# A change to a kernel

A Trainium2 kernel in raw Bass. Each change is traced through the code before it is run; then its result is given, and at the end why.

## The inputs

From the reference program:

~~~python
kernel_name = 'mk_adaln_ffn_d1_seqx_r4_e36ea9'
~~~

The reference program's inputs, by name, type and shape:

~~~text
x: float32 [2, 1024, 256]
cond_512: float32 [2, 128]
L0_cond_W_dec: float32 [128, 7710]
L0_cond_b_dec: float32 [7710]
L0_cond_V: float32 [30, 256]
L0_ffn_w1: float32 [1024, 256]
L0_ffn_w2: float32 [256, 1024]
~~~

## The kernel

This version passes the check below. Parts that the changes do not touch are left out, as marked.

~~~python
import concourse.bass as bass
from concourse import mybir
# ... lines 3 to 8 stand in the diff
AXX = mybir.AxisListType.X
# ... lines 10 to 15 stand in the diff
BANK_RANKS = 15
LOAD_RANKS = ((0, 8), (8, 15), (15, 23), (23, 30))
def adaln_ffn(nc, x, x_tr, small, w_dec, w1_tr, w2_tr, out):
    B, S, D = x.shape
    TPB = S // P
    NT = B * TPB
    DC = D // P
    K = RANKS
    H = w1_tr.shape[2]
    HC = H // P
    HALF = H // 2
    NP = NT // 2
    NQD = NT // 4
    assert B == 2 and D == 2 * P and H == 8 * P and NT == 16
    BLOCKS = 4
# ... lines 31 to 37 stand in the diff
    ctx = ExitStack()
    with ctx:
        def sb(name, shape, dt=FP32):
            return ctx.enter_context(nc.sbuf_tensor(name, shape, dt))
        def pb(name, shape, dt=FP32):
            return ctx.enter_context(nc.psum_tensor(name, shape, dt))
        def sem(name):
# ... lines 45 to 51 stand in the diff
        h_pair = [w_dec_all[:, k * 2 * H:(k + 1) * 2 * H].rearrange("p (i h) -> p i h", i=2) for k in range(NH)]
        small_sb = sb("small_sb", [P, small.shape[1]])
        u_copies = sb("u_copies", [P, DC, K, 32])
        u_sb = sb("u_sb", [P, DC, K, B])
        u_last = sb("u_last", [P, B])
        warm = sb("warm", [P, 1])
# ... lines 58 to 75 stand in the diff
        y_q = [sb(f"y_q{k}", [P, 2, D]) for k in range(2)]
        yq_h = [sb(f"yq_h{k}", [P, 2, D], BF16) for k in range(2)]
        yq_t = sb("yq_t", [P, NP, 2, DC, P], BF16)
        y_inv = sb("y_inv", [P, AHEAD, 2])
        y_rcp = sb("y_rcp", [P, AHEAD, 2])
# ... lines 81 to 96 stand in the diff
        b_dec_last = small_sb[:, 32 + P:33 + P]
        v_sb = small_sb[:, 33 + P:33 + P + D]
        b_dec_sb = small_sb[:, 33 + P + D:].rearrange("p (a k) -> p a k", a=DC)
        ps_h = [pb(f"ps_h{k}", [P, 2, 512]) for k in range(2)]
        ps_y = pb("ps_y", [P, 2, 512])
        ps_o = pb("ps_o", [P, 512])
# ... lines 103 to 122 stand in the diff
        s_small = sem("small_loaded")
        s_wdec = [sem(f"w_dec_loaded{n}") for n in range(LOADS)]
        s_w1 = [sem(f"w1_loaded{a}") for a in range(DC)]
        s_w2 = [sem(f"w2_loaded{n}") for n in range(2)]
        s_xt = [sem(f"x_tr_loaded{n}") for n in range(4)]
        s_x = [sem(f"x_loaded{n}") for n in range(B)]
        s_warm = sem("warm_zeroed")
        s_warmh = sem("warm_h_zeroed")
# ... lines 131 to 136 stand in the diff
        s_uturn = sem("u_turned")
        s_usb = sem("u_ready")
        s_ulast = sem("u_bias_row_product")
        s_ulastc = sem("u_bias_row_ready")
        s_w1sum = sem("w1_magnitudes_summed")
        s_w2sum = sem("w2_magnitudes_summed")
        s_wtot = sem("weight_magnitudes_totalled")
# ... lines 144 to 154 stand in the diff
        y_max_ready = sem("y_max_ready")
        y_inv_ready = sem("y_inv_ready")
        y_rcp_ready = sem("y_rcp_ready")
# ... lines 158 to 163 left out
        mm1_done = sem("mm1_done")
        gelu_done = sem("gelu_done")
        pair_max_ready = sem("pair_max_ready")
        pair_inv_ready = sem("pair_inv_ready")
        pair_rcp_ready = sem("pair_rcp_ready")
        pair_c_ready = sem("pair_c_ready")
        h_max_ready = sem("h_max_ready")
        h_inv_ready = sem("h_inv_ready")
# ... lines 172 to 187 stand in the diff
        store_done = [sem(f"store_done{k}") for k in range(NO)]
        def place(n):
            return n // TPB, n % TPB
        def yqt_count(p):
            return 16 * (p // 2)
        def c1_of(n):
            p, i = n // 2, n % 2
            return c1[:, p, i:i + 1] if p < AHEAD else pair_c[:, p - AHEAD, i:i + 1]
        def c2_of(n):
            return pair_c[:, n // 2, 2 + n % 2:3 + n % 2] if n < SINGLE else c2[:, n:n + 1]
        block = ctx.enter_context(nc.Block())
        @block.sync
        def _(sp):
            def load_wdec(n):
                sp.dma_start(w_dec_all[:, starts[n]:starts[n + 1]], w_dec[:, starts[n]:starts[n + 1]]).then_inc(s_wdec[n], 16)
            def load_xt(n0, n1, done):
                sp.dma_start(x_t[:, n0:n1, :, :], x_tr[:, n0:n1, :, :]).then_inc(done, 16)
            def load_x(b, t0, t1, done):
                sp.dma_start(x_sb[:, b, t0:t1, :], x_v[:, b, t0:t1, :]).then_inc(done, 16)
            def transpose_yq(p):
                sp.wait_ge(yqh_ready, p - 1)
# ... lines 209 to 216 stand in the diff
            def store(n0, n1):
                b, t = place(n0)
                p, i = n0 // 2, n0 % 2
                sp.wait_ge(out_ready, n1)
                sp.dma_start(out_v[:, b, t:t + n1 - n0, :], o_sb[p % NO][:, i:i + n1 - n0, :]).then_inc(store_done[p % NO], 16)
            for a in range(DC):
                sp.dma_start(w1_sb[:, a, :], w1_tr[:, a, :]).then_inc(s_w1[a], 16)
# ... lines 224 to 228 left out
            for n in range(2):
                part = slice(n * HC // 2, (n + 1) * HC // 2)
                sp.dma_start(w2_sb[:, part, :], w2_tr[:, part, :]).then_inc(s_w2[n], 16)
            load_xt(4, 8, s_xt[2])
            load_xt(8, NT, s_xt[3])
            for b in range(B):
# ... lines 235 to 250 stand in the diff
            for k in range(NO):
                sp.wait_ge(store_done[k], 16 * (NP // NO + (1 if k == (NP - 1) % NO else 0)))
        @block.gpsimd
        def _(pool):
            pool.memset(warm_h[:, :], 0.0).then_inc(s_warmh, 1)
            pool.memset(ones[:, :], 1.0).then_inc(s_ones, 1)
            pool.memset(warm[:, :], 0.0).then_inc(s_warm, 1)
            pool.memset(ident[:, :], 0.0).then_inc(s_ident0, 1)
            pool.wait_ge(s_ident0, 1)
            pool.affine_select(out=ident[:, :], in_=ident[:, :], compare_op=ALU.not_equal, fill=1.0, base=0,
# ... lines 261 to 276 stand in the diff
                    pool.wait_ge(yqt_landed[p % 2], yqt_count(p - 2))
# ... lines 278 to 288 stand in the diff
            def quantise_h(n):
                if n < SINGLE:
# ... lines 291 to 329 stand in the diff
            def product_u(n):
                a, h = n // 4, n % 4 // 2
                k0, k1 = (32 * (k - h * BANK_RANKS) for k in LOAD_RANKS[n % 4])
                pe.wait_ge(s_wdec[n], 16)
                for q in range(BLOCKS):
                    last = nc.tensor.matmul(ps_u[a][32 * q:32 * q + 32, h, k0:k1], mu, w_dec_sb[n][:, q, :],
                                            start=True, stop=True)
# ... lines 337 to 346 stand in the diff
                        n = 4 * q + i
                        if q == 0 and a == 0 and i % 2 == 0:
                            pe.wait_ge(s_xt[i // 2], 16)
                        last = nc.tensor.matmul(ps_z[32 * i:32 * i + K, 0:P], u_sb[:, a, :, place(n)[0]], x_t[:, n, a, :],
                                                start=(a == 0), stop=(a == DC - 1))
                if DC - 1 in halves:
                    last.then_inc(z_done, 1)
            def product_y(p):
                pe.wait_ge(z_copied, p // 2 + 1)
                if p >= 2:
                    pe.wait_ge(yq_ready, 2 * p if p > 2 else 2)
                for i in range(2):
                    r = 32 * (2 * (p % 2) + i)
                    last = nc.tensor.matmul(y_of[p][:, i, 0:D], z_t[p // 2][r:r + K, :], v_sb[r:r + K, :], start=True, stop=True)
                last.then_inc(y_done, 1)
            def transpose_yq(n):
# ... lines 363 to 369 stand in the diff
                if n < 3:
                    pe.wait_ge(yqt_copied, n + 1)
                elif n >= 4 and n % 2 == 0:
                    pe.wait_ge(yqt_landed[p % 2], yqt_count(p))
                if n == 1:
                    pe.wait_ge(yq_ready, 4)
                if n >= 2:
                    pe.wait_ge(gelu_done, n - 1)
                for half in range(2):
                    for c in range(DC):
# ... lines 380 to 417 stand in the diff
            product_ulast()
            keep_warm(7)
            product_u(0)
            keep_warm(2)
            product_u(1)
# ... lines 423 to 429 stand in the diff
            keep_warm(3)
            pe.wait_ge(s_s1, 1)
# ... lines 432 to 438 left out
            product_y(0)
            product_y(1)
# ... lines 441 to 446 left out
            for a in range(DC):
                pe.wait_ge(s_w1q[a], 1)
            product_1(0)
# ... lines 450 to 492 stand in the diff
                elif p >= 2:
                    act.wait_ge(yqt_done, p)
                for i in range(2):
                    if p < AHEAD:
                        act.wait_ge(y_rcp_ready, 2 * p + 1 + (i if p == 0 else 1))
                    else:
                        act.wait_ge(pair_rcp_ready, p - AHEAD + 1)
                    scale = y_rcp[:, p, i:i + 1] if p < AHEAD else pair_rcp[:, p - AHEAD, i:i + 1]
                    nc.scalar.activation(y_q[p % 2][:, i, :], y_of[p][:, i, 0:D], ACT.Copy,
                                         bias=MAGIC, scale=scale).then_inc(yq_ready, 1)
            def gelu(n):
                act.wait_ge(mm1_done, n + 1)
                if n < 2 * AHEAD:
                    act.wait_ge(c1_ready, n // 2 + 1)
                else:
                    act.wait_ge(pair_c_ready, n // 2 - AHEAD + 1)
                if n >= 2 * NH:
# ... lines 510 to 521 stand in the diff
            act.wait_ge(s_w1[0], 16)
            magnitudes(w1_sb[:, 0, :], w1_sum[:, 0:1], s_w1sum)
            act.wait_ge(s_s1, 2)
            for a in range(DC):
                round_w(w1_r[:, a, :], w1_sb[:, a, :], s_rcp[:, 0:1], s_w1r[a])
# ... lines 527 to 590 stand in the diff
            def turn_u(a, h):
                ranks = slice(h * BANK_RANKS, (h + 1) * BANK_RANKS)
# ... lines 593 to 595 left out
                nc.vector.tensor_tensor(u_sb[:, a, ranks, :], u_copies[:, a, ranks, 0:B],
                                        b_dec_sb[:, a, ranks].unsqueeze(2).broadcast_to([P, BANK_RANKS, B]), ALU.add).then_inc(s_usb, 1)
            def add_u_last(q):
                dve.wait_ge(z_done, q + 1)
                if q == 0:
                    dve.wait_ge(s_ulastc, 1)
                b = place(4 * q)[0]
                nc.vector.tensor_scalar(z_t[q][:, :], ps_z[:, 0:P], u_last[:, b:b + 1], None, ALU.add).then_inc(z_copied, 1)
            def y_maximum(p, i0=0, i1=2):
                dve.wait_ge(y_done, p + 1)
                nc.vector.tensor_reduce(y_max[p][:, i0:i1], y_of[p][:, i0:i1, 0:D], AXX, ALU.max,
                                        apply_absolute_value=True).then_inc(y_max_ready, i1 - i0)
            def y_scales(p, i0=0, i1=2):
                dve.wait_ge(y_max_ready, 2 * p + i1)
                nc.vector.tensor_scalar(y_inv[:, p, i0:i1], y_max[p][:, i0:i1], EPS, 1.0 / QMAX,
                                        ALU.max, ALU.mult).then_inc(y_inv_ready, i1 - i0)
                dve.wait_ge(y_inv_ready, 2 * p + i1)
                nc.vector.reciprocal(y_rcp[:, p, i0:i1], y_inv[:, p, i0:i1]).then_inc(y_rcp_ready, i1 - i0)
            def copy_yqt(n):
# ... lines 615 to 633 stand in the diff
                                        apply_absolute_value=True).then_inc(h_max_ready, 1)
            def h_scales(n):
                dve.wait_ge(h_max_ready, n - SINGLE + 1)
                nc.vector.tensor_scalar(h_inv[:, n:n + 1], h_max[:, n:n + 1], EPS, 1.0 / QMAX,
                                        ALU.max, ALU.mult).then_inc(h_inv_ready, 1)
                dve.wait_ge(h_inv_ready, n - SINGLE + 1)
                nc.vector.reciprocal(h_rcp[:, n:n + 1], h_inv[:, n:n + 1]).then_inc(h_rcp_ready, 1)
            def output(n):
                b, t = place(n)
                dve.wait_ge(mm2_done, n + 1)
                if n < SINGLE:
                    dve.wait_ge(pair_c_ready, n // 2 + 1)
                else:
                    dve.wait_ge(c2_ready, n - SINGLE + 1)
                if n == 0:
                    dve.wait_ge(s_x[0], 16)
                if n == TPB:
                    dve.wait_ge(s_x[1], 16)
                p, i = n // 2, n % 2
                if p >= NO and i == 0:
                    dve.wait_ge(store_done[p % NO], 16 * (p // NO))
                nc.vector.scalar_tensor_tensor(o_sb[p % NO][:, i, :], o_of[n], c2_of(n), x_sb[:, b, t, :],
                                               ALU.mult, ALU.add).then_inc(out_ready, 1)
# ... lines 657 to 670 stand in the diff
            add_u_last(0)
# ... lines 672 to 733 stand in the diff
    import numpy as _np
    B, S, D = x.shape
    K, H = L0_cond_V.shape[0], L0_ffn_w1.shape[0]
    DC, HC, TPB = D // P, H // P, S // P
    assert K == RANKS
    def quadrants(rows):
        a = _np.zeros((4, 32) + rows.shape[1:], rows.dtype)
        a[:, :K] = rows
        return a.reshape((P,) + rows.shape[1:])
    x_tr = x.reshape(B, P, TPB, DC, P).transpose(4, 0, 2, 3, 1).reshape(P, B * TPB, DC, P)
    small = _np.concatenate([_np.tile(cond_512.T, (1, 32 // B)), quadrants(L0_cond_W_dec[:, D * K:].T).T,
                             quadrants(L0_cond_b_dec[D * K:, None]), quadrants(L0_cond_V),
                             L0_cond_b_dec[:D * K].reshape(DC, P, K).transpose(1, 0, 2).reshape(P, -1)], axis=1)
    w = L0_cond_W_dec[:, :D * K].reshape(P, DC, 4, 32, K).transpose(0, 1, 2, 4, 3)
    w_dec = _np.concatenate([w[:, a, :, k0:k1, :].reshape(P, -1) for a in range(DC) for k0, k1 in LOAD_RANKS], axis=1)
    w1_tr = L0_ffn_w1.T.reshape(DC, P, H).transpose(1, 0, 2)
    w2_tr = L0_ffn_w2.T.reshape(HC, P, D).transpose(1, 0, 2)
    return {"x": x, "x_tr": x_tr, "small": small, "w_dec": w_dec, "w1_tr": w1_tr, "w2_tr": w2_tr}
def kernel(**inputs):
# ... lines 753 to 758 left out
    for name, a in _laid_out(**{name: _np.asarray(a) for name, a in inputs.items()}).items():
        a = _np.ascontiguousarray(a)
        arrays[f"in_{name}_dram"] = a
        args.append(nc.dram_tensor(f"in_{name}_dram", a.shape, _mybir.dt.from_np(a.dtype), kind="ExternalInput").ap())
# ... lines 763 to 766 left out
~~~

## The check

Each version is built for the chip and then run in the instruction-level simulator with its race detector on. The run must end, and the outputs must be finite and agree with the reference within bounds. A version can fail by a data race, a semaphore race, a deadlock, NaN or inf, wrong values, a read of memory that it has not written, or a refusal by the build. The simulator fills memory that was never written with NaN and refuses most reads of bytes that still belong to an earlier tile.

## Change 1, to the kernel above

~~~diff
--- before.py
+++ after.py
@@ -3,6 +3,7 @@
 from contextlib import ExitStack
 FP32 = mybir.dt.float32
 BF16 = mybir.dt.bfloat16
+FP16 = mybir.dt.float16
 I16 = mybir.dt.int16
 ALU = mybir.AluOpType
 ACT = mybir.ActivationFunctionType
@@ -10,6 +11,7 @@
 P = 128
 OFFSET = 16384.0
 MAGIC = 1.5 * 2 ** 23 + OFFSET
+H_OFFSET = 1024.0 + 128.0
 EPS = 1e-5
 QMAX = 127.0
 RANKS = 30
@@ -31,7 +33,8 @@
     BN = BANK_RANKS * 32
     LOADS = DC * len(LOAD_RANKS)
     LAG = 6
-    PAIRS, AHEAD = 5, 3
+    PAIRS, AHEAD = 7, 3
+    Y_PAIRS = NP - AHEAD
     SINGLE = 2 * PAIRS
     x_v = x.rearrange("b (p t) c -> p b t c", t=TPB)
     out_v = out.rearrange("b (p t) c -> p b t c", t=TPB)
@@ -45,7 +48,7 @@
             return ctx.enter_context(nc.semaphore(name))
         x_sb = sb("x_sb", [P, B, TPB, D])
         x_t = sb("x_t", [P, NT, DC, P])
-        NH, NQ, NB, NO = 3, 3, 3, 2
+        NH, NB, NO = 3, 4, 4
         w_dec_all = sb("w_dec_all", [P, D * K])
         starts = [sum(BLOCKS * 32 * (k1 - k0) for k0, k1 in (LOAD_RANKS * DC)[:n]) for n in range(LOADS + 1)]
         w_dec_sb = [w_dec_all[:, starts[n]:starts[n + 1]].rearrange("p (q n) -> p q n", q=BLOCKS) for n in range(LOADS)]
@@ -58,18 +61,20 @@
         warm_h = sb("warm_h", [P, 512], BF16)
         ident = sb("ident", [P, P])
         ident_h = sb("ident_h", [P, P], BF16)
+        ident_f = sb("ident_f", [P, P], FP16)
+        offsets = sb("offsets", [P, P], FP16)
         ones = sb("ones", [P, P])
         w1_sb = sb("w1_sb", [P, DC, H])
         w2_sb = sb("w2_sb", [P, HC, D])
-        w1_r = sb("w1_r", [P, DC, H])
-        w2_r = sb("w2_r", [P, HC, D])
-        w1_n = sb("w1_n", [P, DC, H], BF16)
-        w2_n = sb("w2_n", [P, HC, D], BF16)
+        w1_r = sb("w1_r", [P, DC, H], I16)
+        w2_r = sb("w2_r", [P, HC, D], I16)
         w1_t = sb("w1_t", [P, DC, H], BF16)
-        w2_t = sb("w2_t", [P, HC, D], BF16)
+        w2_t = sb("w2_t", [P, HC, D], FP16)
+        w2_off = sb("w2_off", [P, D], FP16)
         w_abs = sb("w_abs", [P, H])
         w1_sum = sb("w1_sum", [P, 2])
-        w2_sum = sb("w2_sum", [P, 2])
+        w2_sum = sb("w2_sum", [P, 3])
+        w_all = sb("w_all", [P, 2])
         s12 = sb("s12", [P, 4])
         s_rcp = sb("s_rcp", [P, 2])
         z_t = [sb(f"z_t{k}", [P, P]) for k in range(NQD)]
@@ -81,16 +86,14 @@
         c1 = sb("c1", [P, AHEAD, 2])
         pair_inv = sb("pair_inv", [P, PAIRS, 4])
         pair_rcp = sb("pair_rcp", [P, PAIRS, 4])
-        first_max = sb("first_max", [P, 4])
+        pair_max = sb("pair_max", [P, PAIRS, 4])
         pair_c = sb("pair_c", [P, PAIRS, 4])
-        h_q = [sb(f"h_q{k}", [P, H]) for k in range(NQ)]
-        hq_h = [sb(f"hq_h{k}", [P, H], BF16) for k in range(NB)]
-        hq_t = [sb(f"hq_t{k}", [P, HC, P], BF16) for k in range(LAG)]
+        hq_h = [sb(f"hq_h{k}", [P, H], FP16) for k in range(NB)]
+        hq_t = [sb(f"hq_t{k}", [P, HC, P], FP16) for k in range(LAG)]
         h_max = sb("h_max", [P, NT])
         h_inv = sb("h_inv", [P, NT])
         h_rcp = sb("h_rcp", [P, NT])
         c2 = sb("c2", [P, NT])
-        last_max = sb("last_max", [P, 2])
         o_sb = [sb(f"o_sb{k}", [P, 2, D]) for k in range(NO)]
         mu = small_sb[:, 0:32]
         w_dec_last = small_sb[:, 32:32 + P]
@@ -103,20 +106,19 @@
         ps_z = pb("ps_z", [P, 512])
         def low_half(t):
             return t.bitcast(BF16).rearrange("p (n two) -> p n two", two=2)[:, :, 0]
-        def bf16_blocks(bank, n):
-            return bank[:, 0:n * P // 2].bitcast(BF16).rearrange("p (c q) -> p c q", c=n)
+        def blocks(bank, n, dt=BF16):
+            return bank[:, 0:n * P // 2].bitcast(dt).rearrange("p (c q) -> p c q", c=n)
         yq_low = [low_half(y_q[k][:, :, :].rearrange("p t c -> p (t c)")) for k in range(2)]
-        hq_low = [low_half(h_q[k][:, :]) for k in range(NQ)]
         ps_u = [ps_y, ps_h[1]]
         ps_ulast = ps_h[0][:, 0, 0:B]
         ps_idle = ps_h[0][:, 1, :]
-        ps_sum = ps_z[:, D:D + 1]
-        ps_yqt = [bf16_blocks(ps_o, DC), bf16_blocks(ps_z, DC), bf16_blocks(ps_o, 2 * DC)]
+        ps_sum = [ps_z[:, D:D + 2], ps_y[:, 1, D + 8:D + 11]]
+        ps_off = ps_o[:, 0:D]
+        ps_yqt = [blocks(ps_o, DC), blocks(ps_z, DC), blocks(ps_o, 2 * DC)]
         y_of = [ps_h[1] if p == 1 else ps_y for p in range(NP)]
         y_max = [y_of[p][:, :, D] for p in range(AHEAD)]
-        pair_max = [first_max[:, :]] + [ps_y[:, 0, D:D + 4]] * (PAIRS - 1)
-        ps_hqt = {NT - 2: [bf16_blocks(ps_y[:, half, :], HC // 2) for half in range(2)],
-                  NT - 1: [bf16_blocks(ps_h[0][:, half, :], HC // 2) for half in range(2)]}
+        ps_hqt = {NT - 2: [blocks(ps_y[:, half, :], HC // 2, FP16) for half in range(2)],
+                  NT - 1: [blocks(ps_h[0][:, half, :], HC // 2, FP16) for half in range(2)]}
         o_of = [(ps_o, ps_z)[n % 2][:, 0:D] for n in range(NT)]
         def h_tile(n):
             return h_pair[n // 2 % NH][:, n % 2, :]
@@ -131,6 +133,8 @@
         s_ident0 = sem("ident_zeroed")
         s_ident = sem("ident_ready")
         s_identh = sem("ident_bf16_ready")
+        s_identf = sem("ident_fp16_ready")
+        s_offs = sem("offsets_ready")
         s_ones = sem("ones_ready")
         s_psz = sem("ps_z_zeroed")
         s_u = sem("u_product")
@@ -144,11 +148,12 @@
         s_s1 = sem("w1_scale_ready")
         s_s2 = sem("w2_scale_ready")
         s_w1r = [sem(f"w1_rounded{a}") for a in range(DC)]
-        s_w1n = [sem(f"w1_narrowed{a}") for a in range(DC)]
         s_w1q = [sem(f"w1_ready{a}") for a in range(DC)]
         s_w2r = [sem(f"w2_rounded{n}") for n in range(2)]
-        s_w2n = [sem(f"w2_narrowed{n}") for n in range(2)]
         s_w2q = [sem(f"w2_ready{n}") for n in range(2)]
+        s_wall = sem("weight_total_ready")
+        s_offsum = sem("w2_row_sums")
+        s_w2off = sem("w2_offsets_ready")
         z_done = sem("z_done")
         z_copied = sem("z_copied")
         y_done = sem("y_pair_done")
@@ -172,16 +177,11 @@
         h_rcp_ready = sem("h_rcp_ready")
         c2_ready = sem("c2_ready")
         hq_ready = sem("hq_ready")
-        hqh_first = sem("hq_bf16_first_half_ready")
-        hqh_second = sem("hq_bf16_second_half_ready")
         hqt_landed = [sem(f"hqt_landed{k}") for k in range(LAG)]
         mm2_done = sem("mm2_done")
         out_ready = sem("out_ready")
         hqt14_done = sem("tile14_hqt_half_done")
         hqt14_copied = [sem(f"tile14_hqt_copied{n}") for n in range(2)]
-        last_mm1 = sem("last_mm1_first_half_done")
-        last_gelu = [sem(f"last_gelu_done{n}") for n in range(2)]
-        last_max_ready = sem("last_h_half_maximum")
         last_hq = [sem(f"last_hq_ready{n}") for n in range(2)]
         last_hqt = sem("last_hqt_half_done")
         last_hqt_copied = [sem(f"last_hqt_copied{n}") for n in range(2)]
@@ -209,8 +209,7 @@
                 sp.dma_start_transpose(yq_t[:, p, :, :, :].rearrange("p t c q -> p (t c) q"),
                                        yq_h[p % 2][:, :, :].rearrange("p t c -> p (t c)")).then_inc(yqt_landed[p % 2], 16)
             def transpose_hq(n):
-                sp.wait_ge(hqh_first, n + 1)
-                sp.wait_ge(hqh_second, n + 1)
+                sp.wait_ge(hq_ready, n + 1)
                 if n >= LAG:
                     sp.wait_ge(mm2_done, n - LAG + 1)
                 sp.dma_start_transpose(hq_t[n % LAG][:, :, :], hq_h[n % NB][:, :]).then_inc(hqt_landed[n % LAG], 16)
@@ -235,16 +234,13 @@
                 load_x(b, 0, TPB, s_x[b])
             transpose_yq(AHEAD - 1)
             for p in range(PAIRS):
+                if p < Y_PAIRS:
+                    transpose_yq(p + AHEAD)
+                transpose_hq(2 * p)
+                transpose_hq(2 * p + 1)
                 if p >= LAG // 2:
                     store(2 * p - LAG, 2 * p - LAG + 2)
-                transpose_yq(p + AHEAD)
-                transpose_hq(2 * p)
-                transpose_hq(2 * p + 1)
-            for n in range(SINGLE, NT - 2):
-                if n % 2 == 0:
-                    store(n - LAG, n - LAG + 2)
-                transpose_hq(n)
-            for n in range(NT - 2 - LAG, NT - 2, 2):
+            for n in range(SINGLE - LAG, NT - 2, 2):
                 store(n, n + 2)
             store(NT - 2, NT - 1)
             store(NT - 1, NT)
@@ -261,16 +257,19 @@
                                pattern=[[-1, P]], channel_multiplier=1).then_inc(s_ident, 1)
             pool.wait_ge(s_ident, 1)
             pool.tensor_copy(ident_h[:, :], ident[:, :]).then_inc(s_identh, 1)
+            pool.tensor_copy(ident_f[:, :], ident[:, :]).then_inc(s_identf, 1)
+            pool.memset(offsets[:, :], H_OFFSET).then_inc(s_offs, 1)
             def scale_y(p):
                 pool.wait_ge(y_inv_ready, 2 * p + 2)
                 if p == 0:
                     pool.wait_ge(s_s1, 1)
                 pool.tensor_tensor(c1[:, p, :], y_inv[:, p, :], s12[:, 0:2], ALU.mult).then_inc(c1_ready, 1)
             def scale_pair(p):
+                cols = slice(0 if p < Y_PAIRS else 2, 4)
                 pool.wait_ge(pair_inv_ready, p + 1)
                 if p == 0:
                     pool.wait_ge(s_s2, 1)
-                pool.tensor_tensor(pair_c[:, p, :], pair_inv[:, p, :], s12[:, :], ALU.mult).then_inc(pair_c_ready, 1)
+                pool.tensor_tensor(pair_c[:, p, cols], pair_inv[:, p, cols], s12[:, cols], ALU.mult).then_inc(pair_c_ready, 1)
             def narrow_y(p):
                 pool.wait_ge(yq_ready, 2 * p + 2)
                 if p >= 4:
@@ -278,11 +277,14 @@
                 pool.tensor_scalar(yq_h[p % 2][:, :, :].rearrange("p t c -> p (t c)"),
                                    y_q[p % 2][:, :, :].rearrange("p t c -> p (t c)"), 1.0, -MAGIC,
                                    ALU.mult, ALU.add).then_inc(yqh_ready, 1)
+            def part_of(w, n):
+                return w[:, n * HC // 2:(n + 1) * HC // 2, :].rearrange("p t c -> p (t c)")
             def round_w2(n):
-                part = slice(n * HC // 2, (n + 1) * HC // 2)
                 pool.wait_ge(s_s2, 2)
-                pool.tensor_scalar(w2_r[:, part, :].rearrange("p t c -> p (t c)"), w2_sb[:, part, :].rearrange("p t c -> p (t c)"),
-                                   s_rcp[:, 1:2], MAGIC, ALU.mult, ALU.add).then_inc(s_w2r[n], 1)
+                pool.tensor_scalar(part_of(w2_r, n), part_of(w2_sb, n), s_rcp[:, 1:2], None, ALU.mult).then_inc(s_w2r[n], 1)
+            def clip_w2(n):
+                pool.wait_ge(s_w2r[n], 1)
+                pool.tensor_scalar(part_of(w2_t, n), part_of(w2_r, n), 1.0, -1.0, ALU.min, ALU.max).then_inc(s_w2q[n], 1)
             def scale_h(n):
                 pool.wait_ge(h_inv_ready, n - SINGLE + 1)
                 pool.tensor_tensor(c2[:, n:n + 1], h_inv[:, n:n + 1], s12[:, 2:3], ALU.mult).then_inc(c2_ready, 1)
@@ -291,39 +293,29 @@
                     pool.wait_ge(pair_rcp_ready, n // 2 + 1)
                 else:
                     pool.wait_ge(h_rcp_ready, n - SINGLE + 1)
-                if n >= NQ:
-                    pool.wait_ge(hqh_first, n - NQ + 1)
-                    pool.wait_ge(hqh_second, n - NQ + 1)
-                scale = pair_rcp[:, n // 2, 2 + n % 2:3 + n % 2] if n < SINGLE else h_rcp[:, n:n + 1]
-                pool.tensor_scalar(h_q[n % NQ][:, :], h_tile(n), scale, MAGIC, ALU.mult, ALU.add).then_inc(hq_ready, 1)
-            def narrow_h(n):
-                pool.wait_ge(hq_ready, n + 1)
                 if n >= NB:
                     pool.wait_ge(hqt_landed[(n - NB) % LAG], 16 * ((n - NB) // LAG + 1))
-                pool.tensor_scalar(hq_h[n % NB][:, HALF:], h_q[n % NQ][:, HALF:], 1.0, -MAGIC,
-                                   ALU.mult, ALU.add).then_inc(hqh_second, 1)
-            for p in range(AHEAD):
+                scale = pair_rcp[:, n // 2, 2 + n % 2:3 + n % 2] if n < SINGLE else h_rcp[:, n:n + 1]
+                pool.tensor_scalar(hq_h[n % NB][:, :], h_tile(n), scale, H_OFFSET, ALU.mult, ALU.add).then_inc(hq_ready, 1)
+            for p in range(AHEAD - 1):
                 scale_y(p)
             for n in range(2):
                 round_w2(n)
+            scale_y(AHEAD - 1)
             narrow_y(AHEAD - 1)
+            for n in range(2):
+                clip_w2(n)
             for p in range(PAIRS):
+                quantise_h(2 * p)
                 scale_pair(p)
-                quantise_h(2 * p)
-                narrow_h(2 * p)
-                narrow_y(p + AHEAD)
+                if p < Y_PAIRS:
+                    narrow_y(p + AHEAD)
                 quantise_h(2 * p + 1)
-                narrow_h(2 * p + 1)
-            for n in range(SINGLE, NT - 1):
-                quantise_h(n)
-                if n < NT - 2:
-                    narrow_h(n)
+            quantise_h(NT - 2)
+            for n in range(SINGLE, NT):
                 scale_h(n)
-            scale_h(NT - 1)
         @block.tensor
         def _(pe):
-            def transpose_half(dst, src):
-                return nc.tensor.transpose(dst, src, ident_h[:, :])
             def keep_warm(n):
                 for _ in range(n):
                     nc.tensor.matmul(ps_idle, warm_h[:, 0:P], warm_h[:, :], start=True, stop=True)
@@ -337,10 +329,15 @@
                 last.then_inc(s_u, 1)
             def product_ulast():
                 nc.tensor.matmul(ps_ulast, w_dec_last, mu[:, 0:B], start=True, stop=True).then_inc(s_ulast, 1)
-            def total(part):
+            def total(k, part):
+                nc.tensor.matmul(ps_sum[k], ones[:, :], part, start=True, stop=True).then_inc(s_wtot, 1)
+            def offset_sums():
                 for n in range(2):
-                    last = nc.tensor.matmul(ps_sum, ones[:, :], part[:, n:n + 1], start=(n == 0), stop=(n == 1))
-                last.then_inc(s_wtot, 1)
+                    pe.wait_ge(s_w2q[n], 1)
+                pe.wait_ge(s_identf, 1)
+                for t in range(HC):
+                    last = nc.tensor.matmul(ps_off, ident_f[:, :], w2_t[:, t, :], start=(t == 0), stop=(t == HC - 1))
+                last.then_inc(s_offsum, 1)
             def product_z(q, halves=range(DC)):
                 for a in halves:
                     for i in range(4):
@@ -363,7 +360,7 @@
                 pe.wait_ge(yq_ready, (1, 2, 4)[n])
                 i0, i1 = ((0, 1), (1, 2), (0, 2))[n]
                 for c in range(DC * i0, DC * i1):
-                    last = transpose_half(ps_yqt[n][:, c - DC * i0, :], yq_low[n // 2][:, c * P:(c + 1) * P])
+                    last = nc.tensor.transpose(ps_yqt[n][:, c - DC * i0, :], yq_low[n // 2][:, c * P:(c + 1) * P], ident_h[:, :])
                 last.then_inc(yqt_done, 1)
             def product_1(n):
                 k, p = n % 2, n // 2
@@ -380,38 +377,29 @@
                         last = nc.tensor.matmul(ps_h[k][:, half, :], yq_t[:, p, n % 2, c, :],
                                                 w1_t[:, c, half * HALF:(half + 1) * HALF],
                                                 start=(c == 0), stop=(c == DC - 1))
-                    if n == NT - 1 and half == 0:
-                        last.then_inc(last_mm1, 1)
                 last.then_inc(mm1_done, 1)
             def product_2(n):
                 k = n % LAG
-                if n < NT - 2:
-                    pe.wait_ge(hqt_landed[k], 16 * (n // LAG + 1))
-                for half in range(2):
-                    if n == 0:
-                        pe.wait_ge(s_w2q[half], 1)
-                    if n >= NT - 2:
-                        pe.wait_ge((hqt14_copied, last_hqt_copied)[n - NT + 2][half], 1)
+                if n == 0:
+                    pe.wait_ge(s_offs, 1)
+                    pe.wait_ge(s_w2off, 1)
                 if n == 1:
                     pe.wait_ge(z_copied, NQD)
                 if n >= 2:
                     pe.wait_ge(out_ready, n - 1)
+                nc.tensor.matmul(o_of[n], offsets[:, :], w2_off[:, :], start=True, stop=False)
+                if n < NT - 2:
+                    pe.wait_ge(hqt_landed[k], 16 * (n // LAG + 1))
                 for t in range(HC):
-                    last = nc.tensor.matmul(o_of[n], hq_t[k][:, t, :], w2_t[:, t, :], start=(t == 0), stop=(t == HC - 1))
+                    if n >= NT - 2 and t % (HC // 2) == 0:
+                        pe.wait_ge((hqt14_copied, last_hqt_copied)[n - NT + 2][t // (HC // 2)], 1)
+                    last = nc.tensor.matmul(o_of[n], hq_t[k][:, t, :], w2_t[:, t, :], start=False, stop=(t == HC - 1))
                 last.then_inc(mm2_done, 1)
-            def transpose_14(half):
-                if half == 0:
-                    pe.wait_ge(hq_ready, NT - 1)
+            def transpose_hq(n, half):
                 for t in range(HC // 2):
                     c = half * HC // 2 + t
-                    last = transpose_half(ps_hqt[NT - 2][half][:, t, :], hq_low[(NT - 2) % NQ][:, c * P:(c + 1) * P])
-                last.then_inc(hqt14_done, 1)
-            def transpose_last(half):
-                pe.wait_ge(last_hq[half], 1)
-                for t in range(HC // 2):
-                    c = half * HC // 2 + t
-                    last = transpose_half(ps_hqt[NT - 1][half][:, t, :], hq_low[(NT - 1) % NQ][:, c * P:(c + 1) * P])
-                last.then_inc(last_hqt, 1)
+                    last = nc.tensor.transpose(ps_hqt[n][half][:, t, :], hq_h[n % NB][:, c * P:(c + 1) * P], ident_f[:, :])
+                last.then_inc((hqt14_done, last_hqt)[n - NT + 2], 1)
             pe.wait_ge(s_warmh, 1)
             keep_warm(9)
             pe.wait_ge(s_small, 16)
@@ -423,7 +411,7 @@
             pe.wait_ge(s_ones, 1)
             pe.wait_ge(s_psz, 1)
             pe.wait_ge(s_w1sum, 2)
-            total(w1_sum)
+            total(0, w1_sum[:, :])
             for n in range(2, LOADS - 1):
                 keep_warm(2)
                 product_u(n)
@@ -450,43 +438,45 @@
             pe.wait_ge(yqt_copied, 2)
             pe.wait_ge(s_xt[2], 16)
             product_z(1)
+            pe.wait_ge(s_w2sum, 3)
+            total(1, w2_sum[:, :])
             transpose_yq(2)
             product_1(1)
-            pe.wait_ge(s_w2sum, 2)
-            pe.wait_ge(z_copied, 2)
-            total(w2_sum)
+            pe.wait_ge(s_s2, 1)
             product_y(2)
             product_1(2)
+            product_1(3)
             pe.wait_ge(s_xt[3], 16)
-            pe.wait_ge(s_s2, 1)
             product_z(2)
             product_y(3)
-            product_1(3)
+            product_1(4)
+            product_1(5)
+            product_y(4)
+            offset_sums()
             pe.wait_ge(z_copied, 3)
             product_z(3)
-            product_y(4)
-            for j in range(4, NT):
+            for j in range(6, NT):
                 product_1(j)
-                for n in {14: (8, 9), 15: (10, 11)}.get(j, (j - LAG,)):
-                    if n >= 0:
-                        product_2(n)
-                if j % 2 == 1 and j // 2 < PAIRS:
-                    product_y(j // 2 + AHEAD)
+                product_2(j - LAG)
+                if j % 2 == 1 and j // 2 + 2 < NP:
+                    product_y(j // 2 + 2)
+            product_2(NT - 6)
+            product_2(NT - 5)
+            pe.wait_ge(hq_ready, NT - 1)
+            for half in range(2):
+                transpose_hq(NT - 2, half)
             product_2(NT - 4)
             for half in range(2):
-                transpose_14(half)
-            for half in range(2):
-                transpose_last(half)
+                pe.wait_ge(last_hq[half], 1)
+                transpose_hq(NT - 1, half)
             for n in range(NT - 3, NT):
                 product_2(n)
         @block.scalar
         def _(act):
-            def copy_q(dst, src):
-                return nc.scalar.activation(dst, src.bitcast(I16), ACT.Copy, bias=-OFFSET)
-            def magnitudes(w_half, part, done):
-                nc.scalar.activation(w_abs[:, :], w_half, ACT.Abs, accum_out=part).then_inc(done, 1)
+            def magnitudes(w_part, part, done):
+                nc.scalar.activation(w_abs[:, 0:w_part.shape[1]], w_part, ACT.Abs, accum_out=part).then_inc(done, 1)
             def round_w(dst, src, scale, done):
-                nc.scalar.activation(dst, src, ACT.Copy, bias=MAGIC, scale=scale).then_inc(done, 1)
+                nc.scalar.activation(dst, src, ACT.Copy, scale=scale).then_inc(done, 1)
             def quantise_y(p):
                 if p >= 4:
                     act.wait_ge(yqh_ready, p - 3)
@@ -510,12 +500,6 @@
                     act.wait_ge(hq_ready, n - 2 * NH + 1)
                 nc.scalar.activation(h_tile(n), ps_h[n % 2][:, :, :].rearrange("p a n -> p (a n)"), ACT.Gelu,
                                      scale=c1_of(n)).then_inc(gelu_done, 1)
-            def narrow_h(n):
-                act.wait_ge(hq_ready, n + 1)
-                if n >= NB:
-                    act.wait_ge(hqt_landed[(n - NB) % LAG], 16 * ((n - NB) // LAG + 1))
-                nc.scalar.activation(hq_h[n % NB][:, 0:HALF], h_q[n % NQ][:, 0:HALF], ACT.Copy,
-                                     bias=-MAGIC).then_inc(hqh_first, 1)
             act.dma_start(small_sb[:, :], small).then_inc(s_small, 16)
             act.wait_ge(s_warm, 1)
             nc.scalar.activation(warm[:, :], warm[:, :], ACT.Gelu)
@@ -527,64 +511,47 @@
             act.wait_ge(s_w1sum, 2)
             act.wait_ge(s_w2[0], 16)
             magnitudes(w2_sb[:, 0:HC // 2, :].rearrange("p t c -> p (t c)"), w2_sum[:, 0:1], s_w2sum)
+            act.wait_ge(s_w2sum, 1)
+            act.wait_ge(s_w2[1], 16)
+            magnitudes(w2_sb[:, HC // 2:3 * HC // 4, :].rearrange("p t c -> p (t c)"), w2_sum[:, 1:2], s_w2sum)
             quantise_y(0)
             quantise_y(1)
-            def narrow_w2(n):
-                part = slice(n * HC // 2, (n + 1) * HC // 2)
-                act.wait_ge(s_w2r[n], 1)
-                nc.scalar.activation(w2_n[:, part, :].rearrange("p t c -> p (t c)"), w2_r[:, part, :].rearrange("p t c -> p (t c)"),
-                                     ACT.Copy, bias=-MAGIC).then_inc(s_w2n[n], 1)
             gelu(0)
             gelu(1)
             quantise_y(2)
-            gelu(2)
-            narrow_w2(0)
-            quantise_y(3)
-            gelu(3)
-            narrow_w2(1)
-            narrow_h(0)
-            narrow_h(1)
-            for p in range(2, PAIRS + 1):
-                gelu(2 * p)
-                if p + 2 < NP:
-                    quantise_y(p + 2)
-                gelu(2 * p + 1)
-                narrow_h(2 * p - 2)
-                narrow_h(2 * p - 1)
-            for n in range(SINGLE + 2, NT - 1):
+            for p in range(AHEAD, NP):
+                gelu(2 * p - 4)
+                gelu(2 * p - 3)
+                if p == AHEAD + 1:
+                    act.wait_ge(s_offsum, 1)
+                    nc.scalar.activation(w2_off[:, :], ps_off, ACT.Copy, scale=-1.0).then_inc(s_w2off, 1)
+                quantise_y(p)
+            for n in range(2 * NP - 4, NT):
                 gelu(n)
-                narrow_h(n - 2)
-            narrow_h(NT - 3)
-            for half in range(2):
-                act.wait_ge((last_mm1, mm1_done)[half], (1, NT)[half])
-                act.wait_ge(hq_ready, NT - 2 * NH)
-                nc.scalar.activation(h_tile(NT - 1)[:, half * HALF:(half + 1) * HALF], ps_h[1][:, half, :], ACT.Gelu,
-                                     scale=c1_of(NT - 1)).then_inc(last_gelu[half], 1)
             act.wait_ge(hqt14_done, 1)
             act.wait_ge(mm2_done, NT - 2 - LAG + 1)
-            copy_q(hq_t[(NT - 2) % LAG][:, 0:HC // 2, :], ps_hqt[NT - 2][0]).then_inc(hqt14_copied[0], 1)
+            nc.scalar.activation(hq_t[(NT - 2) % LAG][:, 0:HC // 2, :], ps_hqt[NT - 2][0], ACT.Copy).then_inc(hqt14_copied[0], 1)
             act.wait_ge(h_rcp_ready, NT - SINGLE)
-            act.wait_ge(hqh_second, NT - NQ)
-            nc.scalar.activation(h_q[(NT - 1) % NQ][:, HALF:], h_tile(NT - 1)[:, HALF:], ACT.Copy, bias=MAGIC,
+            act.wait_ge(hqt_landed[(NT - 1 - NB) % LAG], 16 * ((NT - 1 - NB) // LAG + 1))
+            nc.scalar.activation(hq_h[(NT - 1) % NB][:, HALF:], h_tile(NT - 1)[:, HALF:], ACT.Copy, bias=H_OFFSET,
                                  scale=h_rcp[:, NT - 1:NT]).then_inc(last_hq[1], 1)
             act.wait_ge(last_hqt, 2)
             act.wait_ge(mm2_done, NT - 1 - LAG + 1)
-            copy_q(hq_t[(NT - 1) % LAG][:, HC // 2:, :], ps_hqt[NT - 1][1]).then_inc(last_hqt_copied[1], 1)
+            nc.scalar.activation(hq_t[(NT - 1) % LAG][:, HC // 2:, :], ps_hqt[NT - 1][1], ACT.Copy).then_inc(last_hqt_copied[1], 1)
         @block.vector
         def _(dve):
             def copy_q(dst, src):
                 return nc.vector.tensor_scalar(dst, src.bitcast(I16), -OFFSET, None, ALU.add)
-            def magnitudes(w_half, part, done):
-                nc.vector.tensor_reduce(part, w_half, AXX, ALU.add, apply_absolute_value=True).then_inc(done, 1)
-            def scales(k, n, ready):
-                dve.wait_ge(s_wtot, n)
-                nc.vector.tensor_scalar(s12[:, 2 * k:2 * k + 2], ps_sum.broadcast_to([P, 2]), 1.0 / (H * D), EPS,
+            def magnitudes(w_part, part, done):
+                nc.vector.tensor_reduce(part, w_part, AXX, ALU.add, apply_absolute_value=True).then_inc(done, 1)
+            def scales(k, ready):
+                dve.wait_ge(s_wtot, k + 1)
+                nc.vector.tensor_reduce(w_all[:, k:k + 1], ps_sum[k], AXX, ALU.add).then_inc(s_wall, 1)
+                dve.wait_ge(s_wall, k + 1)
+                nc.vector.tensor_scalar(s12[:, 2 * k:2 * k + 2], w_all[:, k:k + 1].broadcast_to([P, 2]), 1.0 / (H * D), EPS,
                                         ALU.mult, ALU.max).then_inc(ready, 1)
                 dve.wait_ge(ready, 1)
                 nc.vector.reciprocal(s_rcp[:, k:k + 1], s12[:, 2 * k:2 * k + 1]).then_inc(ready, 1)
-            def narrow_w(dst, src, ready, done):
-                dve.wait_ge(ready, 1)
-                nc.vector.tensor_scalar(dst, src, -MAGIC, None, ALU.add).then_inc(done, 1)
             def clip_w(dst, src, ready, done):
                 dve.wait_ge(ready, 1)
                 nc.vector.tensor_scalar(dst, src, 1.0, -1.0, ALU.min, ALU.max).then_inc(done, 1)
@@ -615,19 +582,21 @@
                 dve.wait_ge(yqt_done, n + 1)
                 p, i0, i1 = ((0, 0, 1), (0, 1, 2), (1, 0, 2))[n]
                 copy_q(yq_t[:, p, i0:i1, :, :].rearrange("p t c q -> p (t c) q"), ps_yqt[n]).then_inc(yqt_copied, 1)
+            def pair_h_maximum(p):
+                dve.wait_ge(gelu_done, 2 * p + 2)
+                nc.vector.tensor_reduce(pair_max[:, p, 2:4], h_pair[p % NH], AXX, ALU.max,
+                                        apply_absolute_value=True).then_inc(pair_max_ready, 1)
             def pair_y_maximum(p):
                 dve.wait_ge(y_done, p + AHEAD + 1)
-                nc.vector.tensor_reduce(pair_max[p][:, 0:2], ps_y[:, :, 0:D], AXX, ALU.max,
-                                        apply_absolute_value=True).then_inc(pair_max_ready, 1)
-            def pair_h_maximum(p):
-                dve.wait_ge(gelu_done, 2 * p + 2)
-                nc.vector.tensor_reduce(pair_max[p][:, 2:4], h_pair[p % NH], AXX, ALU.max,
+                nc.vector.tensor_reduce(pair_max[:, p, 0:2], ps_y[:, :, 0:D], AXX, ALU.max,
                                         apply_absolute_value=True).then_inc(pair_max_ready, 1)
             def pair_scales(p):
-                dve.wait_ge(pair_max_ready, 2 * p + 2)
-                nc.vector.tensor_scalar(pair_inv[:, p, :], pair_max[p], EPS, 1.0 / QMAX, ALU.max, ALU.mult).then_inc(pair_inv_ready, 1)
+                cols = slice(0 if p < Y_PAIRS else 2, 4)
+                dve.wait_ge(pair_max_ready, 2 * p + 2 if p < Y_PAIRS else p + 1 + Y_PAIRS)
+                nc.vector.tensor_scalar(pair_inv[:, p, cols], pair_max[:, p, cols], EPS, 1.0 / QMAX,
+                                        ALU.max, ALU.mult).then_inc(pair_inv_ready, 1)
                 dve.wait_ge(pair_inv_ready, p + 1)
-                nc.vector.reciprocal(pair_rcp[:, p, :], pair_inv[:, p, :]).then_inc(pair_rcp_ready, 1)
+                nc.vector.reciprocal(pair_rcp[:, p, cols], pair_inv[:, p, cols]).then_inc(pair_rcp_ready, 1)
             def h_maximum(n):
                 dve.wait_ge(gelu_done, n + 1)
                 nc.vector.tensor_reduce(h_max[:, n:n + 1], h_tile(n), AXX, ALU.max,
@@ -657,14 +626,13 @@
             nc.vector.memset(ps_z[:, :], 0.0).then_inc(s_psz, 1)
             dve.wait_ge(s_w1[1], 16)
             magnitudes(w1_sb[:, 1, :], w1_sum[:, 1:2], s_w1sum)
-            scales(0, 1, s_s1)
+            scales(0, s_s1)
             dve.wait_ge(s_small, 16)
             dve.wait_ge(s_ulast, 1)
             nc.vector.tensor_scalar(u_last[:, :], ps_ulast, b_dec_last, None, ALU.add).then_inc(s_ulastc, 1)
             turn_u(0, 0)
             for a in range(DC):
-                narrow_w(w1_n[:, a, :], w1_r[:, a, :], s_w1r[a], s_w1n[a])
-                clip_w(w1_t[:, a, :], w1_n[:, a, :], s_w1n[a], s_w1q[a])
+                clip_w(w1_t[:, a, :], w1_r[:, a, :], s_w1r[a], s_w1q[a])
             turn_u(0, 1)
             turn_u(1, 0)
             turn_u(1, 1)
@@ -672,62 +640,45 @@
             for i in range(2):
                 y_maximum(0, i, i + 1)
                 y_scales(0, i, i + 1)
+            copy_yqt(0)
             y_maximum(1)
-            copy_yqt(0)
             y_scales(1)
             copy_yqt(1)
             dve.wait_ge(s_w2[1], 16)
-            magnitudes(w2_sb[:, HC // 2:, :].rearrange("p t c -> p (t c)"), w2_sum[:, 1:2], s_w2sum)
+            magnitudes(w2_sb[:, 3 * HC // 4:, :].rearrange("p t c -> p (t c)"), w2_sum[:, 2:3], s_w2sum)
             add_u_last(1)
+            scales(1, s_s2)
             copy_yqt(2)
-            scales(1, 2, s_s2)
             y_maximum(2)
             y_scales(2)
-            def clip_w2(n):
-                part = slice(n * HC // 2, (n + 1) * HC // 2)
-                clip_w(w2_t[:, part, :], w2_n[:, part, :], s_w2n[n], s_w2q[n])
             for p in range(PAIRS):
+                pair_h_maximum(p)
+                if p < Y_PAIRS:
+                    pair_y_maximum(p)
+                pair_scales(p)
+                if p < 2:
+                    add_u_last(p + 2)
                 if p >= LAG // 2:
                     output(2 * p - LAG)
                     output(2 * p - LAG + 1)
-                if p == 0:
-                    pair_h_maximum(p)
-                pair_y_maximum(p)
-                if p > 0:
-                    pair_h_maximum(p)
-                pair_scales(p)
-                if p == 0:
-                    add_u_last(2)
-                    add_u_last(3)
-                    clip_w2(0)
-                if p == 1:
-                    clip_w2(1)
-            for n in range(SINGLE, NT - 1):
-                output(n - LAG)
-                if n == NT - 2:
-                    output(n - LAG + 1)
+            for n in range(SINGLE, NT):
                 h_maximum(n)
                 h_scales(n)
-            output(SINGLE)
-            for half in range(2):
-                dve.wait_ge(last_gelu[half], 1)
-                nc.vector.tensor_reduce(last_max[:, half:half + 1], h_tile(NT - 1)[:, half * HALF:(half + 1) * HALF], AXX,
-                                        ALU.max, apply_absolute_value=True).then_inc(last_max_ready, 1)
-            dve.wait_ge(last_max_ready, 2)
-            nc.vector.tensor_tensor(h_max[:, NT - 1:NT], last_max[:, 0:1], last_max[:, 1:2], ALU.max).then_inc(h_max_ready, 1)
-            h_scales(NT - 1)
+                if n == SINGLE:
+                    output(SINGLE - LAG)
             dve.wait_ge(h_rcp_ready, NT - SINGLE)
-            dve.wait_ge(hqh_first, NT - NQ)
-            nc.vector.tensor_scalar(h_q[(NT - 1) % NQ][:, 0:HALF], h_tile(NT - 1)[:, 0:HALF], h_rcp[:, NT - 1:NT], MAGIC,
+            dve.wait_ge(hqt_landed[(NT - 1 - NB) % LAG], 16 * ((NT - 1 - NB) // LAG + 1))
+            nc.vector.tensor_scalar(hq_h[(NT - 1) % NB][:, 0:HALF], h_tile(NT - 1)[:, 0:HALF], h_rcp[:, NT - 1:NT], H_OFFSET,
                                     ALU.mult, ALU.add).then_inc(last_hq[0], 1)
+            output(SINGLE - LAG + 1)
             dve.wait_ge(hqt14_done, 2)
             dve.wait_ge(mm2_done, NT - 2 - LAG + 1)
-            copy_q(hq_t[(NT - 2) % LAG][:, HC // 2:, :], ps_hqt[NT - 2][1]).then_inc(hqt14_copied[1], 1)
-            output(SINGLE + 1)
+            nc.vector.tensor_copy(hq_t[(NT - 2) % LAG][:, HC // 2:, :], ps_hqt[NT - 2][1]).then_inc(hqt14_copied[1], 1)
+            output(SINGLE - LAG + 2)
             dve.wait_ge(last_hqt, 1)
             dve.wait_ge(mm2_done, NT - 1 - LAG + 1)
-            copy_q(hq_t[(NT - 1) % LAG][:, 0:HC // 2, :], ps_hqt[NT - 1][0]).then_inc(last_hqt_copied[0], 1)
-            for n in range(SINGLE + 2, NT):
+            nc.vector.tensor_copy(hq_t[(NT - 1) % LAG][:, 0:HC // 2, :], ps_hqt[NT - 1][0]).then_inc(last_hqt_copied[0], 1)
+            for n in range(SINGLE - LAG + 3, NT):
                 output(n)
 _OUT = (2, 1024, 256)
 def _laid_out(x, cond_512, L0_cond_W_dec, L0_cond_b_dec, L0_cond_V, L0_ffn_w1, L0_ffn_w2):
~~~

### Trace

1. Hunks in the diff's order.
- Constants: FP16, `H_OFFSET`; `PAIRS` 5 to 7, `Y_PAIRS = NP - AHEAD` = 5, `SINGLE` = 14; `LAG` stays 6.
- Buffers: `NB`, `NO` become 4; `h_q`, `w1_n`, `w2_n` go; `ident_f`, `offsets`, `w2_off`, `w_all`, `pair_max` come; `w1_r`, `w2_r` become I16; `hq_h`, `hq_t`, `w2_t` become FP16.
- PSUM: `ps_sum` becomes `ps_z[:, D:D + 2]` and `ps_y[:, 1, D + 8:D + 11]`; `ps_off` lies in `ps_o`.
- Semaphores: new `s_identf`, `s_offs`, `s_wall`, `s_offsum`, `s_w2off`; narrowing and half-tile ones go.
- SP: `transpose_hq` waits on `hq_ready`; stores come after the transposes.
- Pool: `clip_w2`, one-step `quantise_h`, conditional columns, new order.
- PE: `total(k, part)`, `offset_sums`, offset matmul in `product_2`, a new main order with `product_y(j // 2 + 2)`.
- ACT: a three-part w2 sum, `w2_off`, new loops.
- DVE: `scales` through `w_all`, clips from I16, a pair loop with outputs at the end of the body, a new tail.

2. Arithmetic. Is the offset removed exactly? `hq_h` holds q + 1152, in the fp16 binade from 1024 to 2048, where spacing is 1. `offset_sums` gives the sum over t of `w2_t[p, t, d]`, at most 8 in magnitude, and `w2_off` negates it. `offsets` times `w2_off` gives -1152 times the column sum. The largest sum, about 1279 * 1024, is below 2^24. The algebra closes. The int16 rounding mode of `w1_r` is not stated by the Trainium skill; the forecast does not need it.

3. Does `total(1, ...)` collide in `ps_y` bank 1? The earlier user is y pair 0. PE has waited `yqt_copied, 2`; copy 1 follows transpose 1, which waited `yq_ready, 2`, so `quantise_y(0)` has finished both halves. Its scale followed `y_maximum(0)`. Then `scales(1, s_s2)` reads the sums, and PE waits `s_s2, 1` before `product_y(2)` overwrites the bank. The PSUM rule on two engines in one bank and quadrant is kept here.

4. `s_w2sum` has increments from ACT and DVE, and ACT waits for 1 before rewriting `w_abs`. Can DVE's increment satisfy that wait? DVE's `magnitudes` follows `copy_yqt(1)`, which needs `transpose_yq(1)`, which needs `yq_ready` 2. That comes from `quantise_y(0)`, behind the ACT wait in ACT's stream. DVE's increment cannot come first. Closed.

5. `ps_off` in `ps_o`: `ps_yqt[2]` is there too. `product_1(2)` waits `yqt_copied, 3` before `offset_sums` in PE order. ACT reads after `s_offsum, 1`, and `product_2(0)` waits `s_w2off, 1`. `offsets` is guarded by `s_offs`, `ident_f` by `s_identf`, `w2_t` by `s_w2q[n]`. Closed.

6. Startup order. PE issues `product_y(2)`, `product_1(2)`, `product_1(3)`, `product_z(2)`, `product_y(3)`. `product_z(2)` overwrites `ps_z`, whose copy 1 is covered by `product_y(2)`'s `z_copied` 2. `product_y(3)` waits `yq_ready` 6, given by `quantise_y(2)` after gelu 0 and 1. DVE p=0 needs `gelu_done` 2 and `y_done` 4, both available, then gives `pair_rcp_ready` 1 and `z_copied` 3. ACT issues gelu 2, gelu 3, `quantise_y(3)`, giving `yq_ready` 8. `product_y(4)` runs and `y_done` is 5.

7. Pool meanwhile: `round_w2` needs `s_s2` 2, `scale_y(2)` needs `y_inv_ready` 6, `narrow_y(2)` needs `yq_ready` 6, and then come both clips. `offset_sums` proceeds. DVE p=1 needs `gelu_done` 4 and `y_done` 5, both reached; it gives `pair_rcp_ready` 2 and `z_copied` 4. ACT runs gelu 4, gelu 5, `w2_off`, `quantise_y(4)`: `yq_ready` 10.

8. PE j=6: `product_1(6)` needs `yqt_landed[1]` 16 from SP's transpose of y pair 3, after `narrow_y(3)`; reached. `product_2(0)` needs `hqt_landed[0]` 16; reached. PE j=7: `product_1(7)`, then `product_2(1)` with `z_copied` 4, then `product_y(7 // 2 + 2)` = `product_y(5)`, with `yq_ready` 10. `y_done` is now 6.

9. DVE p=2: `pair_h_maximum(2)` needs `gelu_done` 6 and `pair_y_maximum(2)` needs `y_done` 2+3+1 = 6; both come. `pair_scales(2)` runs. The output branch is `if p >= LAG // 2`, and 2 < 3, so nothing is output and `out_ready` is 0.

10. PE j=8: `product_1(8)` needs `yqt_landed[0]` 32 and `gelu_done` 7. Pool p=1 narrows y pair 4, and gelu 6 has `pair_c_ready` 1 and `hq_ready` 1, so it proceeds. Next is `product_2(8 - 6)` = `product_2(2)`: `if n >= 2: pe.wait_ge(out_ready, n - 1)` asks for `out_ready` 1. Who gives it? Only `output(0)` can be first, and DVE issues it in trip p=3 as `output(2 * p - LAG)`.

11. In trip p=3 DVE first runs `pair_h_maximum(3)` (`gelu_done` 8, obtainable from tile 7). Then, since 3 < `Y_PAIRS` = 5, it runs `pair_y_maximum(3)`: `dve.wait_ge(y_done, p + AHEAD + 1)` asks for 7. Does any earlier PE instruction give a seventh increment? The printed calls are pairs 0, 1, 2, 3, 4, then pair 5 at j=7. Pair 6 is issued at j=9, after `product_2(3)`, hence behind the blocked `product_2(2)`. PE waits for `output(0)`, DVE waits for `product_y(6)`, and each stands behind the other's wait.

12. Could another engine break the cycle? `y_done` is incremented only in `product_y` and `out_ready` only in `output`. The replaced code differed twice: it issued pair 6 at j=7, and its DVE body put the outputs before the maxima. Both margins were removed. PE lines 441 to 446 are left out, but they sit between pairs 0/1 and the first w1 wait; pair 6 cannot belong there, since `product_y(6)` waits `yq_ready` 12.

13. Remaining places, briefly. Reusing `hq_h` slots waits on the landing of tile n - 4: at n=4, `hqt_landed[0]` 16. The last `pair_scales` trips count p + 1 + 5 maxima: p=5 gives 11, matching 10 + 1. In `scale_pair`, p=5 and 6 skip the unwritten y columns. These close, and the last two lie beyond the stall.

14. Weighing: no race, unwritten read or illegal operand was found before PE trip j=8. The cycle of steps 10 and 11 involves only fixed instruction order and exact counts, so it is met on every schedule. The forecast is a deadlock, with PE at `out_ready` 1 and DVE at `y_done` 7.

Verdict before the run: it deadlocks (chance of passing: 4 in 100).

### Result

The version deadlocked.

~~~text
DeadlockException: Deadlock detected!
simulate(): machine quiescent with 43 timeline(s) still parked — deadlock:
  core 0 I-201: parked on SemWait { wait: SyncWait { sync_type: semaphore, id: 166, ant_name: Some("pair_rcp_ready"), wait_mode: sem_ge_imm, wait_value: Some(4), wait_reg: None }, receive_overhead_ns: 8 }
  core 0 I-499: parked on SemWait { wait: SyncWait { sync_type: semaphore, id: 180, ant_name: Some("out_ready"), wait_mode: sem_ge_imm, wait_value: Some(1), wait_reg: None }, receive_overhead_ns: 29 }
~~~

## Trying a fix

Steps 10 and 11 found it: PE is parked at `out_ready` 1 in `product_2(2)`, while DVE needs `y_done` 7 before `output(0)`. The other printed wait, `pair_rcp_ready` 4, is Pool's `quantise_h(6)`, starved by DVE trip 3. Outputs must precede the maxima.

~~~diff
--- before.py
+++ after.py
@@ -653,4 +653,7 @@
             y_scales(2)
             for p in range(PAIRS):
+                if p >= LAG // 2:
+                    output(2 * p - LAG)
+                    output(2 * p - LAG + 1)
                 pair_h_maximum(p)
                 if p < Y_PAIRS:
@@ -659,7 +662,4 @@
                 if p < 2:
                     add_u_last(p + 2)
-                if p >= LAG // 2:
-                    output(2 * p - LAG)
-                    output(2 * p - LAG + 1)
             for n in range(SINGLE, NT):
                 h_maximum(n)
~~~

Trip 3 outputs need only `mm2_done` 2 and `pair_c_ready` 1. They release `product_2(2)`, `product_2(3)` and `product_y(6)`. Trip 4 outputs likewise release `product_y(7)`, and trips 5 and 6 give `out_ready` 6 and 8. No buffer or count changes. The tail recounts to completion. The remaining risk is a value fault that the stall hid, such as the int16 rounding of the weights. Chance of passing: 88 in 100.

The patched version passed the check.

The pass confirms that DVE's order closed the cycle; it was not run on a chip. "Outputs must precede the maxima" is too strong: outputs 0 and 1 need only precede `pair_y_maximum(3)`, and outputs 2 and 3 `pair_y_maximum(4)`. Or PE could issue `product_y(6)` before `product_2(2)` and `product_y(7)` before `product_2(4)`; a change to trip 3 alone would leave the same cycle in trip 4, between `out_ready` 3 and `y_done` 8. "Need only" omits `s_x[0]` 16. The patch cures the fault, but gives up the change's maxima-before-outputs order: from trip 3 the maxima stand behind `mm2_done` waits.

## Why change 1 failed

The deciding rule comes from the code: each engine's stream meets its waits in written order. Before the change, `product_y(j // 2 + AHEAD)` issued pair 6 at j=7, and DVE's outputs stood ahead of the maxima. The Trainium skill's page on debugging hangs names unsatisfiable semaphore waits as a cause, so a chip would hang too.

The trace in hindsight. The forecast was right, and steps 10 and 11 decided it. The message does not print DVE's wait for `y_done`, but `pair_rcp_ready` 4 still pending fits DVE stopped ahead of `pair_scales(3)`. Step 12 touches left-out PE lines, but excludes pair 6 there by its printed wait for `yq_ready` 12. Step 2 left the int16 rounding open; the deadlocked run gave no values, while the patched version keeps that conversion and agrees with the reference. The pass showed no second fault behind the stall.

To carry over. When a change reorders a software pipeline over two engines or alters its prefetch distance, walk both streams from the first trip whose buffer-reuse wait is live, and check in each later trip too that the release it needs is not behind a wait for work the blocked engine issues later.
